# A change to a kernel

A Trainium2 kernel in raw Bass. Each change is traced through the code before it is run; then its result is given, and at the end why.

## The inputs

From the reference program:

~~~python
kernel_name = 'mk_decoder_preln_d1_seqx_r2_241b6b'
~~~

The reference program's inputs, by name, type and shape:

~~~text
x: float32 [8, 224, 512]
ctx_1024: float32 [8, 750, 512]
L0_attn_mask: int32 [2, 1024]
L0_attn_q_w: float32 [512, 512]
L0_attn_q_b: float32 [512]
L0_attn_k_w: float32 [512, 512]
L0_attn_k_b: float32 [512]
L0_attn_v_w: float32 [512, 512]
L0_attn_v_b: float32 [512]
L0_attn_out_w: float32 [512, 512]
L0_attn_out_b: float32 [512]
L0_xattn_Wq: float32 [512, 512]
L0_xattn_bq: float32 [512]
L0_xattn_Wkv: float32 [512, 1024]
L0_xattn_bkv: float32 [1024]
L0_xattn_Wo: float32 [512, 512]
L0_xattn_bo: float32 [512]
L0_ffn_Wr: float32 [8, 512]
L0_ffn_br: float32 [8]
L0_ffn_Wl1: float32 [8, 512, 2048]
L0_ffn_bl1: float32 [8, 2048]
L0_ffn_Wl2: float32 [8, 1024, 512]
L0_ffn_bl2: float32 [8, 512]
L0_ffn_biases_N: float32 [8]
~~~

## The kernel

This version passes the check below. Parts that the changes do not touch are left out, as marked.

~~~python
from contextlib import ExitStack
import numpy as np
import concourse.bass as bass
from concourse import mybir
F32 = mybir.dt.float32
F32R = mybir.dt.float32r
I32 = mybir.dt.int32
U32 = mybir.dt.uint32
ALU = mybir.AluOpType
ACT = mybir.ActivationFunctionType
AX = mybir.AxisListType
P = 128
BANK = 512
B, S, D = 8, 224, 512
CTX = 750
# ... lines 16 to 19 left out
CR = CTX // 6
# ... lines 21 to 24 left out
STEPS = B * GROUPS
# ... lines 26 to 40 left out
class Core:
# ... lines 42 to 56 left out
    def sb(self, name, shape, dt=F32):
        return self.stack.enter_context(self.nc.sbuf_tensor(name, shape, dt))
    def bank(self, name):
        return self.stack.enter_context(self.nc.psum_tensor(name, [P, BANK], F32))
    def sem(self, name):
        self.sems.append(self.nc.alloc_semaphore(name=name))
# ... lines 63 to 77 left out
def opening_phase(nc, sems, *, x, ctx, weights, biases, q, k, v, middle, w_raw, xh, k_lin_out, k_hot_out, q_rows_out, first_qk, first_ctx, first_max, ident):
# ... lines 79 to 91 left out
    def note(table, *key):
        table[key] = len(table)
# ... lines 94 to 99 left out
    for kk in range(KT):
        note(turn_at, "h", 0, kk)
    for ch in range(CHUNKS):
        for n in ("wq", "wk"):
            for m in range(KT):
                note(prod_at, n, ch, m)
        for t in range(TT):
            note(prod_at, "wv", ch, t)
            if ch + 1 < CHUNKS:
                note(turn_at, "h", ch + 1, t)
            for hh in scores_at(ch, t):
                note(prod_at, "first", hh)
    with Core(nc, sems) as c:
# ... lines 113 to 185 left out
        with nc.Block() as block:
# ... lines 187 to 301 left out
            def _(pe):
# ... lines 303 to 337 left out
                def project(n, ch, m):
# ... lines 339 to 344 left out
                    elif ch == 0 and n in BY_ROWS:
                        pe.wait_ge(w_ready[n], m + 1 - (EARLY if n == "wq" else 0))
                    elif ch == 0 and m == 0:
# ... lines 348 to 359 left out
                def first_scores(hh):
                    bank = bank_for_products("first", hh)
                    if hh == 0:
                        pe.wait_ge(first_loaded, 6 * DMA)
                    rows = slice(0, 3 * DH)
                    for t in range(2):
                        last = pe.matmul(bank[0:QR, S * t:S * t + S], first_qk[0][rows, hh, QR * t:QR * t + QR], first_qk[1][rows, hh, :],
                                         start=(t == 0), stop=True, skip_group_check=True)
                    last.then_inc(o_ready, 1)
                for ch in range(CHUNKS):
# ... lines 370 to 372 left out
                    for t in range(TT):
# ... lines 374 to 376 left out
                        for hh in scores_at(ch, t):
                            first_scores(hh)
# ... lines 379 to 451 left out
            def _(dve):
# ... lines 453 to 511 left out
                def key_rows(part):
# ... lines 513 to 518 left out
                    elif part == 1:
# ... lines 520 to 523 left out
                    elif part == 2:
                        row_then(dve.tensor_scalar(grid[:, :], grid[:, :], has_key[:, :], slopes[:, :], ALU.mult, ALU.mult))
                    elif part == 3:
# ... lines 527 to 536 left out
                def first_maximum(hh):
                    u = prod_at["first", hh]
                    dve.wait_ge(o_ready, u + 1)
                    dve.tensor_reduce(first_max[:, :, hh], o_bank[u % OB][0:QR, 0:2 * S].rearrange("p (t k) -> p t k", t=2), AX.X, ALU.max).then_inc(o_free, 1)
# ... lines 541 to 595 left out
def middle_phase(nc, sems, *, x, ctx, middle, biases, q1, k1, v1, k2, v2, q2, x1, k_lin, k_hot, q_rows, first, second, part_max, row_max, ident):
# ... lines 597 to 607 left out
    NK = S // QR
    KA = 3 * DH
    KB = KA + 4
    LIN = CTX - 2 * CR
# ... lines 612 to 626 left out
    def note(table, *key):
        table[key] = len(table)
    for s in range(STEPS):
        for hh in range(4):
            if unit_at(s, hh) is not None:
                note(prod_at, "ctx", *unit_of(unit_at(s, hh)))
            if hh == 0:
                note(turn_at, "max", s)
            if hh == 3:
                b = s // 4 - 1
                if b >= 0 and s % 4 == 0:
                    for t in range(2):
                        note(prod_at, "out", b, t)
                if b >= 0 and s % 4 == 2:
                    for m in range(KT):
                        note(prod_at, "q", b, m)
            for kk in blocks_at(s, hh):
                note(turn_at, "h", s // 4 - 1, kk)
    for n in late_units[0:2]:
        note(prod_at, "ctx", *unit_of(n))
    for t in range(2):
        note(prod_at, "out", B - 1, t)
    for n in late_units[2:5]:
        note(prod_at, "ctx", *unit_of(n))
    for kk in range(KT):
        note(turn_at, "h", B - 1, kk)
    for m in range(KT):
        note(prod_at, "q", B - 1, m)
# ... lines 655 to 657 left out
    with Core(nc, sems, clears=True) as c:
# ... lines 659 to 737 left out
        with nc.Block() as block:
# ... lines 739 to 892 left out
            def _(pe):
# ... lines 894 to 922 left out
                def turn_max(s):
                    bank = bank_for_turn("max", s)
                    if s:
                        pe.wait_ge(max_done, 4 * s)
                    for t in range(2):
                        last = pe.transpose(bank[0:4, QR * t:QR * t + QR], row_max[:, t, :], ident[0:QR, 0:QR])
                    last.then_inc(t_ready, 1)
# ... lines 930 to 956 left out
                def first_scores(s, hh):
                    if hh == 0:
                        pe.wait_ge(qk_loaded[(s - 1) % SLOTS], ((s - 1) // SLOTS + 1) * (6 * DMA))
                    if s > 1 or hh:
                        pe.wait_ge(max_done, 4 * (s - 1) + hh)
                    for t in range(2):
                        last = pe.matmul(s_bank[0:QR, S * t:S * t + S], q_at[s][0:KA, hh, QR * t:QR * t + QR], k_at[s][0:KA, hh, :],
                                         start=(t == 0), stop=True, skip_group_check=True)
                    last.then_inc(s_ready, 1)
# ... lines 966 to 994 left out
                def cross_scores(n):
# ... lines 996 to 1003 left out
                    pe.matmul(cross_bank[n % 3][0:QR, 0:LIN], part_q[0:KA + 4, hh, QR * t:QR * t + QR], part_k[0:KA + 4, hh, 0:LIN],
                              start=True, stop=True).then_inc(cross_ready, 1)
                turn_max(0)
# ... lines 1007 to 1009 left out
                first_scores(1, 0)
                second_scores(0, 1)
                first_scores(1, 1)
                project_ctx(2)
                for hh in (2, 3):
                    second_scores(0, hh)
                    first_scores(1, hh)
                for s in range(1, STEPS):
                    for hh in range(4):
                        if unit_at(s, hh) is not None:
                            project_ctx(unit_at(s, hh))
                        if hh == 0:
                            turn_max(s)
                            if s + 1 < STEPS:
                                first_scores(s + 1, 0)
# ... lines 1025 to 1033 left out
                        if s + 1 < STEPS and hh < 3:
                            first_scores(s + 1, hh + 1)
# ... lines 1036 to 1063 left out
            def _(act):
# ... lines 1065 to 1077 left out
                def keys_hi(n):
# ... lines 1079 to 1085 left out
                    elif ch + 1 < CHUNKS:
# ... lines 1087 to 1108 left out
                for s in range(STEPS):
                    for hh in range(4):
# ... lines 1111 to 1114 left out
                        if unit_at(s, hh) is not None:
# ... lines 1116 to 1130 left out
            def _(dve):
# ... lines 1132 to 1153 left out
                def maximum(s, hh):
                    dve.wait_ge(s_ready, 4 * (s - 1) + hh + 1)
                    dve.tensor_reduce(row_max[:, :, hh], s_bank[0:QR, 0:2 * S].rearrange("p (t k) -> p t k", t=2), AX.X, ALU.max).then_inc(max_done, 1)
# ... lines 1157 to 1193 left out
                def cross_maximum(n):
                    dve.wait_ge(cross_ready, n + 1)
                    dve.tensor_reduce(part_max[:, n // 8, n % 8 // 2, n % 2, 0:1], cross_bank[n % 3][0:QR, 0:LIN], AX.X, ALU.max).then_inc(cross_done, 1)
                for s in range(STEPS):
                    if s == 1:
                        dve.wait_ge(bias_loaded, 2 * DMA)
                    for hh in range(4):
                        if unit_at(s, hh) is not None:
# ... lines 1202 to 1245 left out
def cross_phase(nc, sems, *, q, k, v, x1, k_lin, k_hot, q_rows, first, second, third, w_out, b_out, w_route, b_route, choice_bias, x2, h_out, own_rows, first_h, routing, places, experts, signals, part_max, w1, w2, ident):
    NK, RP = CTX // CR, 3
    LIN = (NK - 2) * CR
    FAR = CTX - LIN
    KQ = 3 * DH
    KD = KQ + 4
    KB = KD + 4
    SLOTS = GROUPS
    SB = 3
    rows2 = "(t p) d -> p t d"
    v_parts = len(row_parts(CR))
    z, pick, mask, before = routing
    rows, x_row, table, table_sb = places["rows"], places["x_row"], places["table"], places["table_sb"]
    w1_raw, w2_raw, w1_hi, w1_lo = (experts[n] for n in ("w1_raw", "w2_raw", "w1_hi", "w1_lo"))
    w2_hi, xT_hi, xT_lo = experts["w2_hi"], experts["xT_hi"], experts["xT_lo"]
    GOES = {20: (0, 8), 28: (8, FIRST_TILES)}
    RANKED = {20: 3, 28: 2}
    MOST = 8
    STORING = 25
    def first_units(s):
        return range(RP) if s > 1 else (RP - 1,)
    s_at, st_at = {}, {}
    def note(table, *key):
        table[key] = len(table)
# ... lines 1270 to 1282 stand in the diff
                note(s_at, "out", (s - 5) // 4, hh // 2)
            if s >= 6 and s % 4 == 2 and hh == 3:
                note(st_at, "h", (s - 6) // 4, 0)
                note(st_at, "h", (s - 6) // 4, 1)
            if s >= 7 and s % 4 == 3 and hh == 0:
# ... lines 1288 to 1295 stand in the diff
        note(st_at, "h", B - 1, t)
    note(s_at, "route", B - 1)
    with Core(nc, sems) as c:
        LOADED = 2
        (q0, k0), (q1, k1), (q2, k2) = first_parts(first), first_parts(second), first_parts(third)
        q_st = [q0, q1, q2, c.sb("a_q_st3", [KB, 4, S], F32R)]
        k_st = [k0, k1, k2, c.sb("a_k_st3", [KB, 4, CTX], F32R)]
        d_hi = c.sb("a_d_hi", [P, HEADS, P], F32R)
        d_lo = c.sb("a_d_lo", [P, HEADS // 2, P], F32R)
        rel_q = c.sb("a_rel_q", [QR, 2, QR], F32R)
        rel_k = c.sb("a_rel_k", [CR, 2, QR], F32R)
        prob = [c.sb("a_prob0", [CR, 4, NK, S])]
        part_sum = [c.sb("a_part_sum0", [CR, 4, 2, S])]
        v_sb = c.sb("a_v_sb", [CR, SLOTS, NK, P])
        ones = c.sb("a_ones", [CR, DH])
        prob += [c.sb("a_prob1", [CR, 4, NK, S])]
        part_sum += [c.sb("a_part_sum1", [CR, 4, 2, S])]
        row_max = c.sb("a_row_max", [QR, 2, 8])
        rinv = c.sb("a_rinv", [P, S])
        o_f = c.sb("a_o_f", [P, S])
        o_split = c.sb("a_o_split", [P, 2, GROUPS, S], F32R)
        w_raw = rows
# ... lines 1318 to 1381 left out
        s_ready = c.sem("a_s_ready")
        s_free = c.sem("a_s_free")
        st_ready = c.sem("a_st_ready")
        st_free = c.sem("a_st_free")
        max_ready = c.sem("a_max_ready")
# ... lines 1387 to 1413 left out
        with nc.Block() as block:
            @block.sync
            def _(sp):
                def load_qk(s):
                    b, g, i = s // GROUPS, s % GROUPS, s % SLOTS
                    if s >= SLOTS:
                        sp.wait_ge(st_ready, st_at["s", s - SLOTS, 3, RP - 1] + 1)
# ... lines 1421 to 1435 left out
                def store_x2(b):
                    sp.wait_ge(s_free, s_at["out", b, 1] + 1)
# ... lines 1438 to 1447 left out
                def load_expert(s):
                    sp.wait_ge(st_ready, st_at["s", s, 3, RP - 1] + 1)
# ... lines 1450 to 1472 left out
                for s in range(STEPS):
# ... lines 1474 to 1476 left out
                    elif s + SLOTS == STEPS:
# ... lines 1478 to 1486 left out
                    if batch_at(s, 1) is not None:
                        store_x2(batch_at(s, 1))
                    if batch_at(s, 2) is not None:
# ... lines 1490 to 1499 left out
            def _(pool):
# ... lines 1501 to 1505 left out
                def load_x(b):
                    if b >= 2:
                        pool.wait_ge(st_ready, st_at["h", b - 2, 1] + 1)
                        pool.wait_ge(h_stored, (b - 1) * DMA)
                        pool.sem_inc(turn, 1)
                    elif b:
# ... lines 1512 to 1518 left out
                def sums(s, heads=range(4)):
# ... lines 1520 to 1522 left out
                    for hh in heads:
                        pool.wait_ge(st_free, st_at["s", s, hh, 1] + 1)
                        pool.tensor_tensor(part_sum[w][:, hh, :, :], prob[w][:, hh, 0:2, :], prob[w][:, hh, 2:4, :], ALU.add).then_inc(sum_done, 1)
                        if s < STORING:
                            pool.wait_ge(st_free, st_at["s", s, hh, 2] + 1)
                            pool.wait_ge(sum_done, sums_before(s) + 2 * hh + 1)
                            pool.tensor_tensor(part_sum[w][:, hh, :, :], part_sum[w][:, hh, :, :], prob[w][:, hh, 4:6, :], ALU.add).then_inc(sum_done, 1)
                def split_o(s):
                    g = s % GROUPS
                    pool.wait_ge(of_ready, s + 1)
                    if s >= GROUPS and g == 0:
                        pool.wait_ge(s_ready, s_at["out", s // GROUPS - 1, 1] + 1)
# ... lines 1535 to 1573 left out
                then(pool.iota(row_max[:, :, 0:2], pattern=[[-QR, 2], [0, 2]], base=0, channel_multiplier=-1, **exact))
                then(pool.memset(row_max[:, :, 2:4], -1.0))
# ... lines 1576 to 1583 left out
                for s in range(STEPS):
# ... lines 1585 to 1602 left out
                    if batch_at(s, 2) is not None and batch_at(s, 2) + 2 < B:
                        load_x(batch_at(s, 2) + 2)
                    if batch_at(s, 1) is not None and batch_at(s, 1) + 2 < B:
# ... lines 1606 to 1617 left out
            def _(pe):
                def s_next(*key):
                    n = s_at[key]
# ... lines 1621 to 1623 left out
                def st_next(*key):
                    n = st_at[key]
# ... lines 1626 to 1628 left out
                def keep_clock(bank, n):
                    for _ in range(n):
                        pe.matmul(bank[:, :], w_hi[:, 0, 0:P], w_hi[:, 0, :], start=True, stop=True)
                def keep_clock_early(bank, n, s):
                    for _ in range(n):
                        pe.matmul(bank[:, 0:LIN], k_st[s][0:KD, 0, 0:P], k_st[s][0:KD, 0, 0:LIN], start=True, stop=True)
                def first_scores(s, hh, n):
                    i = s % SLOTS
                    hd = i * 4 + hh
                    if hh == 0 and n == 0:
                        uses = s // SLOTS if i < LOADED else s // SLOTS + 1
                        if uses:
                            pe.wait_ge(qk_loaded[i], uses * (6 * DMA))
                        if LOADED <= s < SLOTS:
                            pe.wait_ge(rows_loaded[s], 3 * DMA)
                    bank = s_next("s", s, hh, n)
                    if s == 0 and n == 2:
                        if hh == 0:
                            keep_clock_early(bank, 4, 0)
                        pe.wait_ge(rest_ready, 1)
                    if s < SLOTS and n == 2:
                        pe.wait_ge(d_ready, hd + 1)
                    if n < 2:
                        units = [(0, n, 0, LIN)]
                    else:
                        units = [(t * FAR, t, LIN, CTX) for t in range(2)]
                    for col, t, k0, k1 in units:
                        last = pe.matmul(bank[0:QR, col:col + k1 - k0], q_st[i][0:KD, hh, QR * t:QR * t + QR], k_st[i][0:KD, hh, k0:k1],
                                         start=(col == 0), stop=(n < 2), skip_group_check=True)
                    if n == 2:
                        last = pe.matmul(bank[0:QR, FAR - QR:FAR + QR], d_hi[0:QR, hd, 0:QR], rel_q[:, :, :].rearrange("p t n -> p (t n)"),
                                         start=False, stop=True, skip_group_check=True)
                    last.then_inc(s_ready, 1)
                def second_scores(s, hh, u):
                    i = s % SLOTS
                    hd = i * 4 + hh
                    bank = st_next("s", s, hh, u)
                    if hh == 0 and u == 0:
                        if s < 2:
                            keep_clock_early(bank, 3, s)
                        pe.wait_ge(st_free, st_at["max", s] + 1)
                    if s == 0 and u == RP - 1:
                        pe.wait_ge(rest_ready, 2)
                    if s < SLOTS and u == RP - 1 and hd % 2 == 0:
                        pe.wait_ge(dlo_ready, hd // 2 + 1)
                    far = u == RP - 1
                    for e in range(2):
                        t = 2 * u + e
                        last = pe.matmul(bank[0:CR, S * e:S * e + S], k_st[i][:, hh, CR * t:CR * t + CR], q_st[i][:, hh, :],
                                         start=(e == 0), stop=not far, skip_group_check=True)
                    if far:
                        out, r = bank[0:CR, QR:QR + S], rel_k[:, :, :].rearrange("p t n -> p (t n)")
                        last = pe.matmul(out, d_hi[0:CR, hd, 0:CR], r, start=False, stop=(hd % 2 == 1), skip_group_check=True)
                        if hd % 2 == 0:
                            last = pe.matmul(out, d_lo[0:CR, hd // 2, 0:CR], r, start=False, stop=True, skip_group_check=True)
                    last.then_inc(st_ready, 1)
                def turn_max(s):
# ... lines 1686 to 1693 stand in the diff
                    for t in range(2):
                        last = pe.transpose(bank[0:8, QR * t:QR * t + QR], row_max[:, t, :], ident[0:QR, 0:QR])
                    last.then_inc(st_ready, 1)
                def values(s):
                    i, w = s % SLOTS, s % 2
                    bank = or_bank[w]
                    pe.wait_ge(st_free, st_at["s", s, 3, 1] + 1)
                    pe.wait_ge(v_loaded[i], (s // SLOTS + 1) * (v_parts * DMA))
                    if s >= 2:
                        pe.wait_ge(of_ready, s - 1)
                    for t in range(NK):
                        if t == 4:
                            pe.wait_ge(st_free, st_at["s", s, 3, 2] + 1)
# ... lines 1707 to 1714 stand in the diff
                    tiles = [(part_sum, 0), (part_sum, 1)] if s < STORING else [(prob, 4), (prob, 5), (part_sum, 0), (part_sum, 1)]
                    for weights, t in tiles:
                        for hh in range(4):
                            last = pe.matmul(bank[DH * hh:DH * hh + DH, S:2 * S], ones[:, :], weights[w][:, hh, t, :],
                                             start=False, stop=((weights, t) == tiles[-1]), skip_group_check=True)
                    last.then_inc(pv_done, 1)
                def project_out(b, t, g0=0, g1=GROUPS):
                    if t == 0:
                        pe.wait_ge(osplit_ready, GROUPS * b + g1)
                        if b == 0:
                            pe.wait_ge(w_ready, KT)
                    bank = s_next("out", b, t) if g0 == 0 else s_bank[s_at["out", b, t] % SB]
                    cols = slice(QR * t, QR * t + QR)
                    for g in range(g0, g1):
                        pe.matmul(bank[0:QR, :], o_split[:, 0, g, cols], w_hi[:, g, :], start=(g == 0), stop=False)
                        pe.matmul(bank[0:QR, :], o_split[:, 0, g, cols], w_lo[:, g, :], start=False, stop=False)
                        last = pe.matmul(bank[0:QR, :], o_split[:, 1, g, cols], w_hi[:, g, :], start=False, stop=(g == GROUPS - 1))
                    if g1 == GROUPS:
                        last.then_inc(s_ready, 1)
                def ranks(s):
                    t0, t1 = GOES[s]
# ... lines 1736 to 1751 left out
                def turn_wr():
                    pe.wait_ge(small_loaded, 3 * DMA)
                    bank = st_next("wr")
                    for kk in range(KT):
                        last = pe.transpose(bank[:, EXPERTS * kk:EXPERTS * kk + EXPERTS], wr_raw[:, P * kk:P * kk + P], ident[0:EXPERTS, 0:EXPERTS])
                    last.then_inc(st_ready, 1)
                def route(b):
                    pe.wait_ge(st_free, st_at["h", b, 1] + 1)
                    if b == 0:
                        pe.wait_ge(st_free, st_at["wr",] + 1)
                    bank = s_next("route", b)
                    for t in range(2):
                        for kk in range(KT):
                            last = pe.matmul(bank[0:QR, EXPERTS * t:EXPERTS * t + EXPERTS], hT[:, kk // 2, kk % 2, QR * t:QR * t + QR], wr_T[:, kk, :],
                                             start=(kk == 0), stop=(kk == KT - 1))
                    last.then_inc(s_ready, 1)
                for hh in range(4):
                    first_scores(0, hh, RP - 1)
                turn_max(0)
                for s in range(-1, STEPS):
                    for hh in range(4):
# ... lines 1773 to 1780 stand in the diff
                            project_out(batch_at(s, 1), hh // 2)
                        if hh == 3 and batch_at(s, 2) is not None:
                            turn_h(batch_at(s, 2))
                        if hh == 0 and batch_at(s, 3) is not None:
# ... lines 1785 to 1794 stand in the diff
                    project_out(B - 1, t, GROUPS - 1, GROUPS)
                pe.wait_ge(of_ready, STEPS)
                keep_clock(or_bank[0], 12)
                turn_h(B - 1)
                route(B - 1)
                pe.wait_ge(row_loaded[0], DMA)
                for kk in range(KT):
                    last = pe.transpose(or_bank[1][:, P * kk:P * kk + P], rows[:, 0, P * kk:P * kk + P], ident[:, :])
                last.then_inc(t_ready, 1)
                keep_clock(or_bank[0], 8)
            @block.scalar
            def _(act):
                def query_rows(s):
                    n = st_at["max", s]
                    act.wait_ge(st_ready, n + 1)
                    act.activation(q_st[s % SLOTS][KQ:KB, :, :], st_bank[n % SB][0:8, 0:S].unsqueeze(1).broadcast_to([8, 4, S]),
                                   ACT.Copy, scale=-1.0).then_inc(st_free, 1)
                def exp(s, hh, u):
                    n = st_at["s", s, hh, u]
                    if s >= 2 and hh == 0 and u == 0:
                        act.wait_ge(pv_done, s - 1)
                    act.wait_ge(st_ready, n + 1)
                    act.activation(prob[s % 2][:, hh, 2 * u:2 * u + 2, :], st_bank[n % SB][0:CR, 0:2 * S].rearrange("p (e q) -> p e q", e=2),
                                   ACT.Exp).then_inc(st_free, 1)
                def hidden_copy(b):
                    for half in range(2):
                        n = st_at["h", b, half]
# ... lines 1822 to 1839 left out
                diagonals(0, (0,))
                act.wait_ge(rel_ready, 1)
                act.activation(rel_q[:, :, :], rel_qf[:, :, :], ACT.Relu).then_inc(rest_ready, 1)
                diagonals(0, (1, 2, 3))
                act.wait_ge(rel_ready, 2)
                act.activation(rel_k[:, :, :], rel_kf[:, :, :], ACT.Relu).then_inc(rest_ready, 1)
                diagonals(1)
                diagonals(2)
                query_rows(0)
                for s in range(-1, STEPS):
                    for hh in range(4):
                        if s == -1 and hh == 1:
                            diagonals(3)
                        if s == 3:
                            if hh == 0:
                                act.wait_ge(dlo_ready, HEADS // 2)
                                act.wait_ge(w_loaded, DMA)
                            act.activation(w_hi[:, hh, :], w_raw[:, hh, :], ACT.Copy).then_inc(whi_ready, 1)
                        if s == 23 and hh == 1:
                            score_exp(20)
                        if s == 29 and hh == 1:
                            score_exp(28)
# ... lines 1862 to 1867 stand in the diff
                            act.activation(wr_T[:, :, :], st_bank[n % SB][:, 0:EXPERTS * KT].rearrange("p (k e) -> p k e", k=KT), ACT.Copy).then_inc(st_free, 1)
                        if hh == 3 and batch_at(s, 2) is not None:
# ... lines 1870 to 1876 stand in the diff
                        act.wait_ge(pv_done, STEPS - 1)
                    act.wait_ge(w1_loaded[q], 2 * DMA)
                    act.activation(w1_hi[q][:, :, :, :], w1_raw[:, q, :, :, :], ACT.Copy).then_inc(w1hi_ready, 1)
                act.wait_ge(pv_done, STEPS)
                for q in range(HCH):
                    act.wait_ge(w2_loaded[q], DMA)
                    act.activation(w2_hi[:, q, :, :], w2_raw[:, q, :, :], ACT.Copy).then_inc(w2hi_ready, 1)
                root(B - 1)
                hidden_copy(B - 1)
                act.wait_ge(t_ready, 1)
                act.activation(xT_hi[:, 0, :, :], or_bank[1][:, :].rearrange("p (k n) -> p k n", k=KT), ACT.Copy).then_inc(xhi_ready, 1)
            @block.vector
            def _(dve):
                done = [0]
                def then(instruction):
                    done[0] += 1
                    instruction.then_inc(chain, 1)
                    dve.wait_ge(chain, done[0])
                def diagonal_rests(g):
                    for hd in range(4 * g, 4 * g + 4, 2):
                        dve.wait_ge(d_ready, hd + 1)
                        dve.tensor_tensor(d_lo[:, hd // 2, :], d_f[:, hd % 4 // 2, :], as_f32(d_hi[:, hd, :]), ALU.subtract).then_inc(dlo_ready, 1)
                def maxima(s, hh):
                    for n in first_units(s):
                        at = s_at["s", s, hh, n]
                        bank = s_bank[at % SB][0:QR, :]
                        if n < 2:
                            out, scores = part_max[:, 1 if s == 1 else 0, hh, n, 0:1], bank[:, 0:LIN]
                        else:
                            out, scores = part_max[:, 1 if s == 1 else 0, hh, :, 1], bank[:, 0:2 * FAR].rearrange("p (t k) -> p t k", t=2)
                        dve.wait_ge(s_ready, at + 1)
                        dve.tensor_reduce(out, scores, AX.X, ALU.max).then_inc(s_free, 1)
                def row_maxima(s):
                    dve.wait_ge(s_free, s_at["s", s, 3, RP - 1] + 1)
                    if s:
                        dve.wait_ge(st_ready, st_at["max", s - 1] + 1)
                    dve.tensor_reduce(row_max[:, :, 4:8].rearrange("p t h -> p h t"), part_max[:, 1 if s == 1 else 0, :, :, :], AX.X, ALU.max).then_inc(max_ready, 1)
                def normalise(s):
                    bank = or_bank[s % 2]
                    dve.wait_ge(pv_done, s + 1)
                    if s:
                        dve.wait_ge(of_ready, s)
                    dve.reciprocal(rinv[:, :], bank[:, S:2 * S]).then_inc(rinv_ready, 1)
                    dve.wait_ge(rinv_ready, s + 1)
                    if s:
                        dve.wait_ge(osplit_ready, s)
                    dve.tensor_tensor(o_f[:, :], bank[:, 0:S], rinv[:, :], ALU.mult).then_inc(of_ready, 1)
                def residual(b, t):
                    if t == 0:
                        if b < B - 1:
                            dve.wait_ge(xb_ready, b + 1)
                        else:
                            dve.wait_ge(last_xb_ready, 1)
                        if b:
                            dve.wait_ge(x2_stored, b * DMA)
                    at = s_at["out", b, t]
                    dve.wait_ge(s_ready, at + 1)
                    dve.tensor_tensor(x_new[:, t, :], s_bank[at % SB][0:QR, :], xh[b % 2][:, t, :], ALU.add).then_inc(s_free, 1)
                def moments(b):
                    dve.wait_ge(s_free, s_at["out", b, 1] + 1)
                    for t in range(2):
                        dve.bn_stats(bn[:, t, :], x_new[:, t, :]).then_inc(bn_done, 1)
# ... lines 1939 to 1948 left out
                def scores_done(b):
                    at = s_at["route", b]
# ... lines 1951 to 1953 left out
                def choose(b0, b1, part):
# ... lines 1955 to 1957 left out
                    if part == 0:
                        dve.wait_ge(s_free, s_at["route", b1 - 1] + 1)
# ... lines 1960 to 1963 left out
                    elif part == 1:
# ... lines 1965 to 1967 left out
                    elif part == 2:
# ... lines 1969 to 1972 left out
                    elif part == 3:
                        then(dve.tensor_tensor(mask[:, tiles, :], pick[0][:, tiles, :], pick[1][:, tiles, :], ALU.add))
                    else:
                        if t0 + n <= FIRST_TILES:
                            for t in range(t0, t0 + n):
                                last = dve.tensor_reduce(before[:, t + 1, :], mask[:, 0:t + 1, :].rearrange("p t e -> p e t"), AX.X, ALU.add)
# ... lines 1979 to 1983 left out
                def slots(s, part):
# ... lines 1985 to 1988 left out
                    if part == 0:
                        at = s_at["rank", s]
# ... lines 1991 to 1998 left out
                    elif part == 1:
                        for j in range(2):
                            then(dve.tensor_tensor(prod[:, 0:n, :], row[:, 0:n, :], pick[j][:, t0:t1, :], ALU.mult))
                            then(dve.tensor_reduce(slot_f[:, j, 0:n], prod[:, 0:n, :], AX.X, ALU.add))
                    elif part == 2:
# ... lines 2004 to 2008 left out
                    elif part == 3:
                        then(dve.tensor_copy(place[go][:, :, :], place_f[:, :, 0:n]))
                        then(dve.tensor_tensor(entry[go][:, :, :, 0], places["token"][:, t0:t1].unsqueeze(1).broadcast_to([QR, 2, n]), lane_f[:, :, 0:n], ALU.subtract))
                    else:
                        then(dve.tensor_reduce(zmax[:, 0:n], z[:, t0:t1, :], AX.X, ALU.max))
                        dve.tensor_tensor(zs[:, 0:n, :], z[:, t0:t1, :], zmax[:, 0:n].unsqueeze(2).broadcast_to(TE), ALU.subtract).then_inc(exp_in, 1)
                def weights(s, part):
# ... lines 2016 to 2019 left out
                    if part == 0:
                        dve.wait_ge(exp_out, go + 1)
                        then(dve.tensor_reduce(esum[:, 0:n], e[:, 0:n, :], AX.X, ALU.add))
                        then(dve.reciprocal(einv[:, 0:n], esum[:, 0:n]))
                        then(dve.tensor_tensor(zs[:, 0:n, :], e[:, 0:n, :], einv[:, 0:n].unsqueeze(2).broadcast_to(TE), ALU.mult))
                    elif part in (1, 2):
                        j = part - 1
                        then(dve.tensor_tensor(prod[:, 0:n, :], zs[:, 0:n, :], pick[j][:, t0:t1, :], ALU.mult))
                        then(dve.tensor_reduce(val[:, j, 0:n], prod[:, 0:n, :], AX.X, ALU.add))
                    else:
                        then(dve.tensor_tensor(vsum[:, 0:n], val[:, 0, 0:n], val[:, 1, 0:n], ALU.add))
                        then(dve.reciprocal(vinv[:, 0:n], vsum[:, 0:n]))
                        then(dve.tensor_tensor(entry[go][:, :, :, 1], val[:, :, 0:n], vinv[:, 0:n].unsqueeze(1).broadcast_to([QR, 2, n]), ALU.mult))
                        dve.sem_inc(entries_ready, 1)
                def split_w1(q):
                    dve.wait_ge(w1hi_ready, q + 1)
                    dve.tensor_tensor(w1_lo[q][:, :, :, :], w1_raw[:, q, :, :, :], as_f32(w1_hi[q][:, :, :, :]), ALU.subtract).then_inc(w1_ready, 1)
                for hh in range(4):
                    maxima(0, hh)
                    if hh < 2:
                        diagonal_rests(hh)
                row_maxima(0)
                diagonal_rests(2)
                for s in range(-1, STEPS):
                    for hh in range(4):
                        if s == 3:
                            if hh == 0:
# ... lines 2047 to 2054 stand in the diff
                            if hh == 0:
                                choose(0, 2, 0)
                                choose(0, 2, 1)
                            elif hh == 2:
                                choose(0, 2, 2)
                                choose(0, 2, 3)
                            elif hh == 3:
                                choose(0, 2, 4)
                        if s == 21 and hh % 2 == 0:
                            slots(20, 1 + hh // 2)
                        if (s, hh) == (22, 1):
                            slots(20, 3)
                        if (s, hh) == (22, 3):
                            slots(20, 4)
                        if s == 24 and hh % 2 == 1:
                            weights(20, hh // 2)
                        if (s, hh) == (25, 0):
                            weights(20, 2)
                        if (s, hh) == (25, 2):
                            weights(20, 3)
                        if (s, hh) == (29, 0):
                            slots(28, 3)
                            slots(28, 4)
                        if (s, hh) == (29, 2):
                            weights(28, 0)
                            weights(28, 1)
                        if (s, hh) == (29, 3):
                            weights(28, 2)
                            weights(28, 3)
                        if hh % 2 == 0 and batch_at(s, 1) is not None:
                            residual(batch_at(s, 1), hh // 2)
                            if hh == 2:
                                moments(batch_at(s, 1))
                        if hh % 2 == 0 and batch_at(s, 2) is not None:
                            hidden(batch_at(s, 2), (hh // 2,))
                        if hh == 0 and batch_at(s, 3) is not None and s < STEPS - 1:
                            scores_done(batch_at(s, 3))
                        if s in (19, 27) and hh:
                            choose((s - 11) // 4, (s - 11) // 4 + 2, hh - 1)
                        if s in (20, 28) and hh < 2:
                            choose((s - 12) // 4, (s - 12) // 4 + 2, hh + 3)
                        if (s, hh) == (20, 3):
# ... lines 2097 to 2104 stand in the diff
                        dve.wait_ge(const_ready, 1)
                    if s == 28:
                        slots(28, 2)
                dve.wait_ge(x_loaded, B * DMA)
                dve.wait_ge(sum_done, sums_before(STEPS))
                dve.tensor_tensor(xh[1][:, :, :], xh[1][:, :, :], out_bias[0:QR, :].unsqueeze(1).broadcast_to([QR, 2, D]),
                                  ALU.add).then_inc(last_xb_ready, 1)
                dve.sem_inc(w1_ready, HCH)
                split_w1(0)
                dve.wait_ge(pv_done, STEPS - 1)
                split_w1(1)
                normalise(STEPS - 2)
                normalise(STEPS - 1)
                scores_done(B - 2)
                for part in range(5):
                    choose(B - 2, B - 1, part)
                for t in range(2):
                    residual(B - 1, t)
                moments(B - 1)
                hidden(B - 1)
                dve.wait_ge(table_loaded, DMA)
                dve.tensor_tensor(table_sb[:, 0:FIRST_STEPS, 0], table_sb[:, 0:FIRST_STEPS, 0],
# ... lines 2127 to 2137 left out
def moe_phase(nc, sems, *, routing, places, experts, signals, h, w1, w2, b1, b2, ident, out):
# ... lines 2139 to 2141 left out
    z, pick, mask, before = routing
# ... lines 2143 to 2147 left out
    with Core(nc, sems, clears=True) as c:
# ... lines 2149 to 2234 left out
        def run(engine, step):
            pairs = pairs_of(engine)
            with engine.Fori(0, LOOPS) as i:
                with engine.If(i < pairs):
                    for k in (1, 2):
                        step(i * 2 + k, i, k)
        with nc.Block() as block:
            @block.sync
            def _(sp):
# ... lines 2244 to 2270 left out
                def step(st, k):
# ... lines 2272 to 2289 left out
                with sp.Fori(0, LOOPS) as i:
                    with sp.If(i < pairs):
                        for k in (1, 2):
                            step(i * 2 + k, k)
# ... lines 2294 to 2297 left out
            def _(pe):
# ... lines 2299 to 2333 left out
                def step(st, i, k):
# ... lines 2335 to 2351 left out
                step(0, 0, 0)
                pe.wait_ge(table_ready, 1)
                run(pe, step)
            @block.scalar
            def _(act):
# ... lines 2357 to 2387 left out
                def step(st, i, k):
# ... lines 2389 to 2421 left out
                step(0, 0, 0)
                run(act, step)
# ... lines 2424 to 2430 left out
            def _(pool):
# ... lines 2432 to 2465 left out
                def step(st, i, k):
# ... lines 2467 to 2504 left out
                run(pool, step)
# ... lines 2506 to 2513 left out
            def _(dve):
# ... lines 2515 to 2543 left out
                def quarter(st, i, k, q, other):
# ... lines 2545 to 2548 left out
                    if other is None:
# ... lines 2550 to 2563 left out
                def step(st, i, k):
# ... lines 2565 to 2580 left out
                def less_max():
                    then(dve.tensor_reduce(zmax[:, :], z[:, FIRST_TILES:TILES, :], AX.X, ALU.max))
                    dve.tensor_tensor(zs[:, :, :], z[:, FIRST_TILES:TILES, :], over_e(zmax[:, :]), ALU.subtract).then_inc(exp_in, 1)
                SE = [1, MOE_STEPS, EXPERTS]
                def step_numbers():
                    dve.wait_ge(rank_ready, 1)
                    then(dve.tensor_tensor(over[:, :, :], total.unsqueeze(2).broadcast_to([P, EXPERTS, MOST_STEPS]), places["iota_m"][:, :, :], ALU.is_gt))
                    then(dve.tensor_reduce(n_steps[:, :], over[:, :, :], AX.X, ALU.add))
                    then(dve.tensor_tensor(steps_before[:, :, :], n_steps[:, :].unsqueeze(1).broadcast_to([P, EXPERTS + 1, EXPERTS]), places["lower"][:, :, :], ALU.mult))
                    then(dve.tensor_reduce(begin[:, :], steps_before[:, :, :], AX.X, ALU.add))
                    then(dve.tensor_tensor(past[:, :, :], places["iota_s"][:, :, :], begin[0:1, 1:EXPERTS + 1].unsqueeze(1).broadcast_to(SE), ALU.is_ge))
                    then(dve.tensor_reduce(expert_f[:, :], past[:, :, :], AX.X, ALU.add))
# ... lines 2593 to 2599 left out
                def begun_steps():
                    then(dve.tensor_tensor(past_steps[:, :, :], past[:, :, :], n_steps[0:1, :].unsqueeze(1).broadcast_to(SE), ALU.mult))
                    then(dve.tensor_reduce(begun[:, :], past_steps[:, :, :], AX.X, ALU.add))
# ... lines 2603 to 2608 left out
                def slots():
                    then(dve.tensor_tensor(row[:, :, :], rank.rearrange("p (t e) -> p t e", e=EXPERTS), places["first_slot"][:, :].unsqueeze(1).broadcast_to(TE), ALU.add))
                    for j in range(2):
                        then(dve.tensor_tensor(prod[:, :, :], row[:, :, :], pick[j][:, FIRST_TILES:TILES, :], ALU.mult))
                        then(dve.tensor_reduce(slot_f[:, j, :], prod[:, :, :], AX.X, ALU.add))
# ... lines 2614 to 2620 left out
                def weights():
                    dve.wait_ge(exp_out, 1)
                    then(dve.tensor_reduce(esum[:, :], e[:, :, :], AX.X, ALU.add))
                    then(dve.reciprocal(einv[:, :], esum[:, :]))
                    then(dve.tensor_tensor(zs[:, :, :], e[:, :, :], over_e(einv[:, :]), ALU.mult))
                    for j in range(2):
                        then(dve.tensor_tensor(prod[:, :, :], zs[:, :, :], pick[j][:, FIRST_TILES:TILES, :], ALU.mult))
                        then(dve.tensor_reduce(val[:, j, :], prod[:, :, :], AX.X, ALU.add))
# ... lines 2629 to 2651 left out
                run(dve, step)
# ... lines 2653 to 2655 left out
def build(nc, d, out):
# ... lines 2657 to 2667 left out
    with Lasting() as sems:
        ident = sems.enter_context(nc.sbuf_tensor("ident", [P, P], F32))
        constants(nc, sems, ident)
        routing = (sems.enter_context(nc.sbuf_tensor("r_z", [QR, TILES, EXPERTS], F32)),
                   [sems.enter_context(nc.sbuf_tensor(f"r_pick{j}", [QR, TILES, EXPERTS], F32)) for j in range(2)],
                   sems.enter_context(nc.sbuf_tensor("r_mask", [QR, TILES, EXPERTS], F32)),
                   sems.enter_context(nc.sbuf_tensor("r_before", [QR, TILES + 1, EXPERTS], F32)))
        row_max = sems.enter_context(nc.sbuf_tensor("m_row_max", [QR, 2, 4], F32))
        part_max = sems.enter_context(nc.sbuf_tensor("part_max", [QR, 2, 4, 2, 2], F32))
        with ExitStack() as three:
# ... lines 2678 to 2683 left out
            first = three.enter_context(nc.sbuf_tensor("first", [P, 2 * KT * D], F32R))
            second = three.enter_context(nc.sbuf_tensor("second", [P, 2 * KT * D], F32R))
            with ExitStack() as both:
# ... lines 2687 to 2690 left out
                opening_phase(nc, sems, x=x, ctx=ctx, ident=ident, middle=middle, w_raw=w_raw, xh=xh, q=q1, k=k1, v=v1, first_qk=step_parts(first), first_ctx=chunk_parts(second), first_max=row_max, k_lin_out=k_lin, k_hot_out=k_hot, q_rows_out=q_rows,
# ... lines 2692 to 2694 left out
                middle_phase(nc, sems, x=x, ctx=ctx, ident=ident, middle=middle, q1=q1, k1=k1, v1=v1, k2=k2, v2=v2, q2=q2, x1=x1,
                             part_max=part_max, row_max=row_max, k_lin=k_lin, k_hot=k_hot, q_rows=q_rows, first=first, second=second,
# ... lines 2697 to 2705 left out
            with ExitStack() as split:
                w1_hi, w1_lo = {}, {}
                for part, q in ((w1_hi, 0), (w1_lo, 0), (w1_hi, 1), (w1_lo, 1), (w1_hi, 2), (w1_hi, 3), (w1_lo, 2), (w1_lo, 3)):
                    part[q] = split.enter_context(nc.sbuf_tensor(f"e_w1_{'hi' if part is w1_hi else 'lo'}{q}", [P, KT, 2, HC], F32R))
# ... lines 2710 to 2717 left out
            cross_phase(nc, sems, q=q2, k=k2, v=v2, x1=x1, part_max=part_max, k_lin=k_lin, k_hot=k_hot, q_rows=q_rows, first=first, second=second, third=third, w_out=d[c + "Wo"], b_out=d[c + "bo"],
# ... lines 2719 to 2742 left out
~~~

## The check

Each version is built for the chip and then run in the instruction-level simulator with its race detector on. The run must end, and the outputs must be finite and agree with the reference within bounds. A version can fail by a data race, a semaphore race, a deadlock, NaN or inf, wrong values, a read of memory that it has not written, or a refusal by the build. The simulator fills memory that was never written with NaN and refuses most reads of bytes that still belong to an earlier tile.

## Change 1, to the kernel above

~~~diff
--- before.py
+++ after.py
@@ -1270,13 +1270,18 @@
     for hh in range(4):
         note(s_at, "s", 0, hh, RP - 1)
     note(st_at, "max", 0)
+    def first_step(s):
+        step = s + 2 if s < 1 else s + 3
+        return step if step < STEPS else None
     for s in range(-1, STEPS):
         for hh in range(4):
             for n in range(RP):
                 if s + 1 < STEPS:
                     note(st_at, "s", s + 1, hh, n)
-                if s + 2 < STEPS and n in first_units(s + 2):
-                    note(s_at, "s", s + 2, hh, n)
+                if first_step(s) is not None and n in first_units(first_step(s)):
+                    note(s_at, "s", first_step(s), hh, n)
+            if s >= 1 and s + 2 < STEPS and hh == 1:
+                note(st_at, "max", s + 2)
             if s == 2 and hh == 3:
                 note(st_at, "wr")
             if s >= 5 and s % 4 == 1 and hh % 2 == 0:
@@ -1288,8 +1293,12 @@
                 note(s_at, "route", (s - 7) // 4)
             if s in GOES and hh == RANKED[s]:
                 note(s_at, "rank", s)
-        if s + 2 < STEPS:
+        if s < 1:
             note(st_at, "max", s + 2)
+        if s == 0:
+            for hh in range(4):
+                for n in range(RP):
+                    note(s_at, "s", 3, hh, n)
     for t in range(2):
         note(s_at, "out", B - 1, t)
     for t in range(2):
@@ -1686,8 +1695,6 @@
                     bank = st_next("max", s)
                     if s < 2:
                         keep_clock_early(bank, 6 - 3 * s, s)
-                    elif s == 31:
-                        keep_clock(bank, 4)
                     pe.wait_ge(max_ready, s + 1)
                     if s == 0:
                         pe.wait_ge(rel_ready, 3)
@@ -1707,8 +1714,6 @@
                         for hh in range(4):
                             pe.matmul(bank[DH * hh:DH * hh + DH, 0:S], v_sb[:, i, t, DH * hh:DH * hh + DH], prob[w][:, hh, t, :],
                                       start=(t == 0), stop=(t == NK - 1), skip_group_check=True)
-                    if s + 2 < STEPS:
-                        turn_max(s + 2)
                     pe.wait_ge(sum_done, sums_before(s + 1))
                     if s == 0:
                         pe.wait_ge(const_ready, 1)
@@ -1773,8 +1778,10 @@
                         for n in range(RP):
                             if s + 1 < STEPS:
                                 second_scores(s + 1, hh, n)
-                            if s + 2 < STEPS and n in first_units(s + 2):
-                                first_scores(s + 2, hh, n)
+                            if first_step(s) is not None and n in first_units(first_step(s)):
+                                first_scores(first_step(s), hh, n)
+                        if s >= 1 and s + 2 < STEPS and hh == 1:
+                            turn_max(s + 2)
                         if s == 2 and hh == 3:
                             turn_wr()
                         if hh % 2 == 0 and batch_at(s, 1) is not None:
@@ -1785,10 +1792,18 @@
                             route(batch_at(s, 3))
                         if s in GOES and hh == RANKED[s]:
                             ranks(s)
+                    if s == 0:
+                        for hh in range(2):
+                            for n in range(RP):
+                                first_scores(3, hh, n)
+                    if s < 1:
+                        turn_max(s + 2)
+                    if s == 0:
+                        for hh in range(2, 4):
+                            for n in range(RP):
+                                first_scores(3, hh, n)
                     if s >= 0:
                         values(s)
-                    else:
-                        turn_max(1)
                 for t in range(2):
                     project_out(B - 1, t, 0, GROUPS - 1)
                 for t in range(2):
@@ -1862,6 +1877,8 @@
                         for n in range(RP):
                             if s + 1 < STEPS:
                                 exp(s + 1, hh, n)
+                        if s >= 1 and s + 2 < STEPS and hh == 1:
+                            query_rows(s + 2)
                         if s == 2 and hh == 3:
                             n = st_at["wr",]
                             act.wait_ge(st_ready, n + 1)
@@ -1870,7 +1887,7 @@
                             hidden_copy(batch_at(s, 2))
                     if batch_at(s, 1) is not None:
                         root(batch_at(s, 1))
-                    if s + 2 < STEPS:
+                    if s < 1:
                         query_rows(s + 2)
                 for q in range(HCH):
                     if q == 2:
@@ -2047,8 +2064,8 @@
                                 dve.wait_ge(small_loaded, 3 * DMA)
                             dve.wait_ge(whi_ready, hh + 1)
                             dve.tensor_tensor(w_lo[:, hh, :], w_raw[:, hh, :], as_f32(w_hi[:, hh, :]), ALU.subtract).then_inc(w_ready, 1)
-                        if s + 2 < STEPS:
-                            maxima(s + 2, hh)
+                        if first_step(s) is not None:
+                            maxima(first_step(s), hh)
                         if s == -1 and hh == 2:
                             diagonal_rests(3)
                         if s == 13:
@@ -2097,8 +2114,12 @@
                             slots(20, 0)
                         if s == 28 and hh >= 2:
                             slots(28, hh - 2)
-                    if s + 2 < STEPS:
-                        row_maxima(s + 2)
+                    if first_step(s) is not None:
+                        row_maxima(first_step(s))
+                    if s == 0:
+                        for hh in range(4):
+                            maxima(3, hh)
+                        row_maxima(3)
                     if 1 <= s < STEPS - 1:
                         normalise(s - 1)
                     if s == 11:
~~~

### Trace

1. Hunks, all in `cross_phase`.
- 1270: adds `first_step(s)` (-1→1, 0→2, s≥1→s+3, None from s=29). Renumbers `s_at["s",…]`; notes `st_at["max", s+2]` after hh==1 for s≥1.
- 1288: the end-of-trip "max" note is kept for s<1 only; step 3's 12 `s_at` notes follow trip 0.
- 1686: drops `keep_clock(bank, 4)` for s==31.
- 1707: drops `turn_max(s + 2)` from `values`.
- 1773: PE `first_scores(first_step(s))`; `turn_max(s + 2)` at hh==1 for s≥1.
- 1785: after trip 0, PE runs step 3 heads 0-1, `turn_max(2)`, heads 2-3, `values(0)`.
- 1862, 1870: ACT `query_rows(s + 2)` moves to hh==1 for s≥1.
- 2047, 2097: DVE `maxima` and `row_maxima` follow `first_step`; step 3 follows trip 0.
Touched: `q_st`, `k_st`, `row_max`, `part_max`, `s_bank`, `st_bank`, `qk_loaded`, `s_ready`, `s_free`, `st_ready`, `st_free`, `max_ready`.

2. Constants. STEPS = B·GROUPS and the code names step 31 and `hd = i * 4 + hh` with four `q_st`, so GROUPS = SLOTS = 4, STEPS = 32. No new buffer, shape or operand form appears; no space sum is needed.

3. Do the tables match the issue order? `s_at`: step 0 (4 units), step 1 (4, trip -1), step 2 (12, trip 0, indices 8-19), step 3 (20-31), step 4 in trip 1, up to step 31 in trip 28. PE issues the same sequence, since `turn_max(2)` between heads counts on `st_ready`. DVE increments `s_free` in that sequence too: `maxima(first_step(s), hh)` precedes `residual`, `scores_done` and `slots` in each hh, and step 3 follows trip 0. `st_at`: max 0 = 0, step 0 = 1-12, max 1 = 13, step 1 = 14-25, max 2 = 26, step 2 heads 0-1 = 27-32, max 3 = 33, heads 2-3 = 34-39. PE and ACT both place max s+2 after hh==1's units and before "wr" and "h". Every step is covered once. The bodies of `s_next`/`st_next` are left out.

4. `max_ready`. `row_maxima` runs for 0, 1, 2, 3, 4, …, 31 in order, so `pe.wait_ge(max_ready, s + 1)` in `turn_max(s)` still means row_maxima(s) is complete. Could row_maxima(s+1) fill the count early? It holds `dve.wait_ge(st_ready, st_at["max", s - 1] + 1)`, so it waits for turn_max(s) to finish. That wait also guards the overwrite of `row_max` against the transpose's read.

5. Deadlock at trip 0? `turn_max(2)` needs `max_ready` 3, from row_maxima(2), which needs `s_free` 20 and `st_ready` 14. PE's step 3 heads 0-1 stand ahead of it, indices 20-25, and with SB = 3 index 23 needs DVE to free index 20. DVE runs row_maxima(2) before `maxima(3, 0)`, and its waits are met by PE work issued earlier, so DVE proceeds. row_maxima(3) needs `st_ready` 27 from turn_max(2), which PE issues before heads 2-3. `first_scores(3, …, 2)` waits `d_ready` ≥ 13-16; `diagonals(3)` is issued by ACT in trip -1. No cycle.

6. Deadlock in a middle trip, s=5? `turn_max(7)` at hh==1 needs row_maxima(7), run at the end of DVE's trip 4, which needs turn_max(6) (PE trip 4) and step 7's units (PE trip 4). All are earlier on PE. `normalise(3)` follows and needs `values(3)`, already issued. DVE's `maxima(8, 0)` comes after it, and PE's `s_bank` waits before `turn_max(7)` reach no further than that and `residual(0, 0)`, whose product PE issues earlier. Closed.

7. Slot loading. `first_scores(s + 3, 0, 0)` in trip s waits `qk_loaded[i]`, with i = (s+3) % 4 = (s-1) % 4. `load_qk(s+3)` waits `st_at["s", s - SLOTS, 3, RP - 1] + 1`, the last second_scores of step s-1, issued in PE trip s-2. The slot's last PE reader is therefore complete before the load, and PE is not waiting on its own later work. For s=1: step 4, slot 0, `uses` = 1, gated on index 12. The SP loop order (lines 1474-1499) is left out, so whether `load_qk(s+3)` sits behind `store_x2`, `load_expert` or a V load that depends on later PE work cannot be traced. If trip s of SP issues load s+SLOTS, load(s+3) is in SP trip s-1, after `store_x2` of trip s-2, whose `s_at["out"]` wait is met in trip s-2.

8. `query_rows` write against PE reads. It writes `q_st[s % SLOTS][KQ:KB]`, eight rows, while `first_scores` reads `[0:KD]`, which includes rows KQ:KD. For query_rows(s+2) in trip s, first_scores(s+2) ran in trip s-1, ahead of turn_max(s+2) on PE; the Trainium skill's page "TensorE: Matmul & The Clock Gate" states that matmuls complete in program order, and ACT waits `st_ready` n+1 on that transpose. Concurrent PE work reads slots (s+1)%4 and (s+3)%4, both different from (s+2)%4. For query_rows(2), step 3 reads slot 3. The reader second_scores(s+2) holds `pe.wait_ge(st_free, st_at["max", s] + 1)`. The slot's load finished before first_scores(s+2). Ordered.

9. `part_max` across `row_maxima(s)` and the next `maxima`. All steps except 1 use index 0. In trip 0 `row_maxima(2)` reads `part_max[:, 0]` and the next DVE instruction, `maxima(3, 0)`, writes `part_max[:, 0, 0, 0, 0:1]`, after `dve.wait_ge(s_ready, at + 1)` with at = 20. What orders this write after the read? Before the change, PE waited `max_ready` s+1 in `turn_max(s)` inside `values(s-2)`, and first_scores(s+1) was issued after it. The `s_ready` wait of maxima(s+1, 0) then implied that row_maxima(s) had completed.

10. After the change that chain is gone. PE issues `first_scores(3, 0, 0)` before `turn_max(2)`; its waits are `qk_loaded[3]`, `rows_loaded[3]` and the bank's `s_free` (at most index 17 or so), none of them `max_ready` 3. So `s_ready` 21 says nothing about row_maxima(2), and DVE has no wait on `max_ready`. The two instructions are adjacent on the queue with no semaphore path between them.

11. The same gap recurs. row_maxima(s+3) ends DVE trip s; maxima(s+4, 0) opens trip s+1; PE's first_scores(s+4, 0, 0) precedes turn_max(s+3) at hh==1. Between them stands `normalise(s - 1)`, whose waits `pv_done` s, `of_ready`, `rinv_ready` do follow instructions: `dve.wait_ge(rinv_ready, s + 1)` waits on a later DVE instruction's completion, which may cover trips s≥1. After trip 0 it is absent: row_maxima(3) is followed by maxima(4, 0), and PE waits `max_ready` 4 only in turn_max(3), after first_scores(4, 0..1). That gives two uncovered pairs, 2→3 and 3→4.

12. Is queue order enough? The Trainium skill's page "VectorE: DVE Perf Modes" describes the drain as a start-to-start gap and not a visibility fence, warns about read-after-write, and notes that an instruction that is not held starts earlier. For write-after-read on one engine the Trainium skill does not say. The kernel itself guards such a pair: `normalise` waits `of_ready` s before rewriting `rinv`, which only DVE reads. No printed line closes steps 10 and 11.

13. Removed blocks. `keep_clock(bank, 4)` carried no wait or increment. `turn_max` in `values` carried the `max_ready` wait whose loss step 10 follows. `values` keeps its `st_free`, `sum_done` and `of_ready` waits.

14. Weighing. Counts, banks and cycles close on the printed lines. The unordered pair on `part_max[:, 0]`, read by row_maxima(2) and rewritten by maxima(3, 0), exists on every schedule and is met right after trip 0. The unseen SP order is only a possible later hang. The forecast is a data race, with a pass possible if same-engine write-after-read counts as ordered.

Verdict before the run: it fails with a data race (chance of passing: 30 in 100).

### Result

The version failed with a data race.

~~~text
RaceCondition: Single-core race (core 0)
WRITE(part_max) without proper synchronization with prior op READ(part_max) which is DVE instruction #679, but this WRITE is only synchronized with DVE instructions through #678.
Prior Instruction I-15345 : DVE TensorReduce wait:S[a_st_ready]>=14 out=[dt.float32@a_row_max_set+4:[[16, 112], [1, 4], [8, 2]]] in=[dt.float32@part_max_set:[[32, 112], [2, 8], [1, 2]]] op=AluOpType.max axis=AxisListType.X  update:S[a_max_ready]++1
[cut]
~~~

## Why change 1 failed

Another version passed the same check. Against the failing version:

~~~diff
--- before.py
+++ after.py
@@ -1918,16 +1918,16 @@
                         at = s_at["s", s, hh, n]
                         bank = s_bank[at % SB][0:QR, :]
                         if n < 2:
-                            out, scores = part_max[:, 1 if s == 1 else 0, hh, n, 0:1], bank[:, 0:LIN]
+                            out, scores = part_max[:, s % 2, hh, n, 0:1], bank[:, 0:LIN]
                         else:
-                            out, scores = part_max[:, 1 if s == 1 else 0, hh, :, 1], bank[:, 0:2 * FAR].rearrange("p (t k) -> p t k", t=2)
+                            out, scores = part_max[:, s % 2, hh, :, 1], bank[:, 0:2 * FAR].rearrange("p (t k) -> p t k", t=2)
                         dve.wait_ge(s_ready, at + 1)
                         dve.tensor_reduce(out, scores, AX.X, ALU.max).then_inc(s_free, 1)
                 def row_maxima(s):
                     dve.wait_ge(s_free, s_at["s", s, 3, RP - 1] + 1)
                     if s:
                         dve.wait_ge(st_ready, st_at["max", s - 1] + 1)
-                    dve.tensor_reduce(row_max[:, :, 4:8].rearrange("p t h -> p h t"), part_max[:, 1 if s == 1 else 0, :, :, :], AX.X, ALU.max).then_inc(max_ready, 1)
+                    dve.tensor_reduce(row_max[:, :, 4:8].rearrange("p t h -> p h t"), part_max[:, s % 2, :, :, :], AX.X, ALU.max).then_inc(max_ready, 1)
                 def normalise(s):
                     bank = or_bank[s % 2]
                     dve.wait_ge(pv_done, s + 1)
~~~

The message names the prior read: a DVE TensorReduce from `part_max` into `a_row_max` waiting `a_st_ready>=14`. That is `row_maxima(2)`, since `st_at["max", 1]` = 13. The write is cut from the message; it is likely `maxima(3, 0)`, the next DVE instruction, which fits "through #678" against #679. Both use `part_max[:, 1 if s == 1 else 0, …]`, index 0.

These lines also stand in the passing kernel. There PE met `pe.wait_ge(max_ready, s + 1)` in `turn_max(s)` before issuing `first_scores(s + 1, …)`, so the `s_ready` wait in `maxima(s + 1, 0)` implied that the read had completed. The change issues `first_scores(3, 0, 0)` ahead of `turn_max(2)`, and that path is lost. The rule comes from the message: queue order on DVE does not order a write after an earlier read.

The repair indexes by `s % 2` in `maxima` and `row_maxima`, so neighbouring steps use different halves. This is a cure: `maxima(s + 2, 0)` reuses the half only behind `first_scores(s + 2, 0, 0)`, which PE issues after `turn_max(s)` and its `max_ready` wait (for step 4, `turn_max(2)`). Harm on a chip is unsettled: the Trainium skill's page "VectorE: DVE Perf Modes" measures only same-engine read-after-write and does not say for write-after-read.

The trace in hindsight. Steps 9 and 10 found the cause and the pair. The "at most index 17 or so" of step 10 holds as an index: index 20 with `SB = 3` reuses the bank of unit 17, which is an `s_free` count of 18, though the body of `s_next` is left out. The result settles step 12's doubt for the checker only. Step 11's second pair, `row_maxima(3)` then `maxima(4, 0)`, was not run to a report; the passing version lacks it, with halves 1 and 0. Step 7 rested on the left-out SP loop; the passing version, with the same schedule, ends in the simulator.

To carry over. When a step's producer is moved earlier in a raw Bass pipeline, check each scratch buffer that one engine reads and then rewrites: find the semaphore path, often through another engine's wait, that put the rewrite after the read's completion, and see whether the move keeps it.
